# A change to a kernel

A Trainium2 kernel in raw Bass. Each change is traced through the code before it is run; then its result is given, and at the end why.

## The inputs

The reference program's inputs, by name, type and shape:

~~~text
x: float32 [4, 512, 128]
ctx_1024: float32 [4, 32, 128]
mask_BxSxS2_bf1: bool [4, 512, 32]
mask_BxS2_bf1: bool [4, 32]
mask_BxS2_ff1: float32 [4, 32]
L0_xattn_qkv_w: float32 [384, 128]
L0_xattn_qkv_b: float32 [384]
L0_xattn_sa_out_w: float32 [128, 128]
L0_xattn_sa_out_b: float32 [128]
L0_xattn_in_proj_w: float32 [384, 128]
L0_xattn_in_proj_b: float32 [384]
L0_xattn_mha_out_w: float32 [128, 128]
L0_xattn_mha_out_b: float32 [128]
L0_xattn_lin1_w: float32 [512, 128]
L0_xattn_lin1_b: float32 [512]
L0_xattn_lin2_w: float32 [128, 512]
L0_xattn_lin2_b: float32 [128]
L0_xattn_ln1_g: float32 [128]
L0_xattn_ln1_b: float32 [128]
L0_xattn_ln2_g: float32 [128]
L0_xattn_ln2_b: float32 [128]
L0_xattn_ln3_g: float32 [128]
L0_xattn_ln3_b: float32 [128]
L0_ffn_w_switch: float32 [128, 8]
L0_ffn_b_switch: float32 [8]
L0_ffn_w1: float32 [8, 128, 512]
L0_ffn_b1: float32 [8, 512]
L0_ffn_w2: float32 [8, 512, 128]
L0_ffn_b2: float32 [8, 128]
L1_xattn_Wq: float32 [128, 128]
L1_xattn_Wkv: float32 [128, 256]
L1_xattn_Wo: float32 [128, 128]
L1_ffn_slot_query: float32 [1, 16, 128]
L1_ffn_d_Wq: float32 [128, 128]
L1_ffn_d_Wk: float32 [128, 128]
L1_ffn_d_Wv: float32 [128, 128]
L1_ffn_d_Wo: float32 [128, 128]
L1_ffn_d_bq: float32 [128]
L1_ffn_d_bk: float32 [128]
L1_ffn_d_bv: float32 [128]
L1_ffn_d_bo: float32 [128]
L1_ffn_c_Wq: float32 [128, 128]
L1_ffn_c_Wk: float32 [128, 128]
L1_ffn_c_Wv: float32 [128, 128]
L1_ffn_c_Wo: float32 [128, 128]
L1_ffn_c_bq: float32 [128]
L1_ffn_c_bk: float32 [128]
L1_ffn_c_bv: float32 [128]
L1_ffn_c_bo: float32 [128]
L1_ffn_e_ln_g: float32 [16, 128]
L1_ffn_e_ln_b: float32 [16, 128]
L1_ffn_e_W1: float32 [16, 128, 512]
L1_ffn_e_b1: float32 [16, 512]
L1_ffn_e_Wg: float32 [16, 128, 512]
L1_ffn_e_bg: float32 [16, 512]
L1_ffn_e_W2: float32 [16, 512, 128]
L1_ffn_e_b2: float32 [16, 128]
L2_xattn_Wq: float32 [64, 128]
L2_xattn_Wk: float32 [64, 128]
L2_xattn_Wv: float32 [64, 128]
L2_xattn_Wout: float32 [128, 64]
L2_ffn_w_g: float32 [128, 8]
L2_ffn_c_fc: float32 [8, 128, 512]
L2_ffn_c_proj: float32 [8, 512, 128]
L3_xattn_wq: float32 [128, 128]
L3_xattn_bq: float32 [128]
L3_xattn_wk: float32 [128, 128]
L3_xattn_bk: float32 [128]
L3_xattn_wv: float32 [128, 128]
L3_xattn_bv: float32 [128]
L3_xattn_wo: float32 [128, 128]
L3_xattn_bo: float32 [128]
L3_ffn_router_w: float32 [8, 128]
L3_ffn_w1: float32 [8, 128, 256]
L3_ffn_b1: float32 [8, 256]
L3_ffn_w2: float32 [8, 256, 128]
L3_ffn_b2: float32 [8, 128]
~~~

## The kernel

This version passes the check below. Parts that the changes do not touch are left out, as marked.

~~~python
from contextlib import ExitStack
import numpy as np
import concourse.bass as bass
from concourse import mybir
ALU = mybir.AluOpType
# ... lines 6 to 11 stand in the diff
P = 128
B = 4
S = 512
D = 128
NK = 32
C = S // P
E = 8
# ... lines 19 to 21 left out
CAP0 = int(0.5 * B * S / E)
CAP2 = int(2 * 1.25 * B * S / E)
CAP2 += CAP2 % 2
SKIP = 1e6
BIG = 1e30
ATT = {
# ... lines 28 to 51 left out
SEQ1 = [("stats", "m0", "x"), ("scale", "xn"), ("turn", "xn", D, None, None), ("project", "L1q"), *attention("L1"),
        ("out", "L1o"),
        ("stats", "out", "x"), ("scale", "xn"), ("turn", "xn", D, None, "CB"), ("project", "Dk"), ("values",),
        ("dscore", 0), ("dscore", 1), ("dturn", 0), ("dturn", 1), ("daverage",)]
SEQ2 = [("project", "CBq"), *attention("CB"), ("out", "CBo"),
        ("stats", "out", "x"), ("scale", "xn"), ("turn", "xn", D, None, None), ("project", "L2q"), *attention("L2"),
# ... lines 58 to 63 stand in the diff
    for step in range(len(stages) + B - 1):
        for t in range(B):
            if 0 <= step - t < len(stages) and stages[step - t]:
# ... lines 67 to 82 left out
CONSTS = [("ident", 128), ("tri", 128), ("ones", 128), ("first", 8), ("base0", 8), ("base2", 8), ("tokid", 16), ("pos", 5)]
# ... lines 84 to 86 left out
def places(fields):
    at, out = 0, {}
    for name, n in fields:
        out[name] = (at, at + n)
        at += n
    return out, at
# ... lines 93 to 95 left out
CON_AT, CON_N = places(CONSTS)
NEG_AT, NEG_N = places(NEGS)
def constants():
    out = np.zeros((P, CON_N), np.float32)
    p = np.arange(P)
    out[:, slice(*CON_AT["ident"])] = np.eye(P)
# ... lines 102 to 109 stand in the diff
        h = np.arange(a["H"])
        out[:, slice(*CON_AT[n + "_dim"])] = (p[:, None] // a["dh"]) == h
        sel = np.zeros((P, a["G"], a["H"]), np.float32)
# ... lines 113 to 123 left out
def build(nc, ins, out):
    ctx = ExitStack()
    with ctx:
        def sb(name, shape, dt=F32):
            return ctx.enter_context(nc.sbuf_tensor(name, shape, dt))
# ... lines 129 to 131 left out
        def sem(name):
            return ctx.enter_context(nc.semaphore(name))
# ... lines 134 to 136 left out
        xs = r_[:, :].rearrange("p (a d) -> p a d", d=D + 1)
        xnR = under("xnR", [P, B, S])
        xn = sb("xn", [P, B * C, D])
# ... lines 140 to 188 left out
        mv = sb("mv", [P, B * C, 2])
        rstd = sb("rstd", [P, B * C])
# ... lines 191 to 199 left out
        m3r = sb("m3r", [1, B, NK], F32R)
        one_r = sb("one_r", [1, P], F32R)
        neg = sb("neg", [16, NEG_N], F32R)
# ... lines 203 to 212 stand in the diff
        slot = sb("slot", [P, 2 * B * C])
        have = sb("have", [P, 2 * B * C])
        wgt = sb("wgt", [P, 2 * B * C])
        to_slot = sb("to_slot", [P, 2 * B * C], U32)
        first_n = sb("first_n", [P, E])
# ... lines 218 to 243 left out
        tok_d = {"m0": nc.dram_tensor("tok0", (E * CAP0, D + 1), F32, kind="Internal").ap(),
                 "m2": nc.dram_tensor("tok2", (E * CAP2, D + 1), F32, kind="Internal").ap()}
        res_d = {"m0": nc.dram_tensor("res0", (B * S, D), F32, kind="Internal").ap(),
                 "m2": nc.dram_tensor("res2", (2 * B * S, D), F32, kind="Internal").ap()}
        ps = [ctx.enter_context(nc.psum_tensor(f"ps{i}", [P, 512], F32)) for i in range(8)]
# ... lines 249 to 258 left out
        idx_ready, sent = sem("idx_ready"), sem("sent")
# ... lines 260 to 266 left out
        stored = sem("stored")
        dve_chain, pool_chain = sem("dve_chain"), sem("pool_chain")
        negs, masks, minus_half, res_ready = sem("negs"), sem("masks"), sem("minus_half"), sem("res_ready")
        var_ready, rstd_ready = tile_sems("var_ready"), tile_sems("rstd_ready")
        tok_ready, turned, xT_ready = sem("tok_ready"), sem("turned"), sem("xT_ready")
        qR_ready = sem("qR_ready")
        proj_mm, proj_ready = sem("proj_mm"), sem("proj_ready")
        out_mm = sem("out_mm")
        kv_rep, k_mm, k_sb, v_mm, v_sb, kv_ready = (sem(n) for n in ("kv_rep", "k_mm", "k_sb", "v_mm", "v_sb", "kv_ready"))
        s_mm, s_max = tile_sems("s_mm"), tile_sems("s_max")
        m_turned, mT_ready = sem("m_turned"), sem("mT_ready")
        blk_mm, blk_sb = tile_sems("blk_mm"), tile_sems("blk_sb")
        av_mm = sem("av_mm")
        h_mm, h_act, y_mm, y_used = sem("h_mm"), sem("h_act"), sem("y_mm"), sem("y_used")
        lg_mm, oh_ready, cum_mm = sem("lg_mm"), sem("oh_ready"), sem("cum_mm")
        gate_e, gate_ep, gate_ready, gT_mm, gT_sb, gb_mm = (sem(n) for n in ("gate_e", "gate_ep", "gate_ready", "gT_mm", "gT_sb", "gb_mm"))
# ... lines 283 to 292 stand in the diff
            lo, hi = COL_AT[name]
            return col[:, lo + i:lo + i + (n or 1)]
        def ROW(name):
            return row[:, slice(*ROW_AT[name])]
        def K(name):
            return con[:, slice(*CON_AT[name])]
        ident = K("ident")
        def bc(ap, shape, axes):
            for i in axes:
                ap = ap.unsqueeze(i)
            return ap.to_broadcast(shape)
# ... lines 304 to 311 left out
        PLACED = {"m0": dict(cap=CAP0, eg=4, ranks=1), "m2": dict(cap=CAP2, eg=1, ranks=2)}
# ... lines 313 to 329 left out
        def _(sp):
# ... lines 331 to 389 left out
            for b in range(B):
                rows = slice(b * SLOTS, (b + 1) * SLOTS)
                sp.dma_start(eb1[rows, :], ins["eb1"]).then_inc(ld_eb, 16)
                sp.dma_start(ebg[rows, :], ins["ebg"]).then_inc(ld_eb, 16)
            for q in range(SLOT_BUFS, SE):
                sp.wait_ge(ey_use, q - SLOT_BUFS + 1)
                slot_load(q)
            sp.wait_ge(ey_use, SE)
# ... lines 398 to 402 left out
                sp.dma_start(out[t].rearrange("(c p) d -> p c d", p=P), x[:, C * t:C * t + C, :]).then_inc(stored, 16)
            sp.wait_ge(stored, 16 * B)
# ... lines 405 to 411 stand in the diff
            wr = {k: W(k) for k in ("wr0", "wr2", "wr3")}
# ... lines 413 to 420 stand in the diff
                return stage
            def project(name):
                k = n["turn"] - 1
                n["proj"] += 1
                w = wq[name]
                width = w.shape[1]
                def stage(t):
                    pe.wait_ge(xT_ready, 4 * k + t + 1)
                    mm(ps[2 * t + 1][0:width, :], w, xT[:, t, :], start=True, stop=True).then_inc(proj_mm, 1)
                return stage
            def out_tokens(name):
                w = wout[name]
                width = w.shape[0]
                k = n["proj" if name == "L0so" else "turn"] - 1
                def stage(t):
                    if name == "L0so":
                        pe.wait_ge(proj_ready, 4 * k + t + 1)
                    else:
                        pe.wait_ge(xT_ready, 4 * k + t + 1)
                    src, bank = (qT, 0) if name == "L0so" else (xT, 1)
                    for c in range(C):
                        last = mm(ps[2 * t + bank][:, cols(c)], src[0:width, t, cols(c)], w, start=True, stop=True)
                    last.then_inc(out_mm, 1)
                return stage
            def up(f):
                k, blk = n["turn"] - 1, n["blk"]
                n["blk"] += 1
                def stage(t):
                    if f == 0:
                        pe.wait_ge(xT_ready, 4 * k + t + 1)
                        pe.wait_ge(ld_w2, 32)
                    if f >= 2:
                        pe.wait_ge(blk_sb[t], blk - 1)
                    mm(ps[2 * t + 1 - f % 2][:, :], W("L0l1")[:, cols(f)], xT[:, t, :], start=True, stop=True).then_inc(blk_mm[t], 1)
# ... lines 455 to 457 left out
                def stage(t):
                    pe.wait_ge(blk_sb[t], blk)
                    for c in range(C):
                        for f in range(4):
                            last = mm(ps[2 * t + 1][:, cols(c)], big[:, f, t, cols(c)], W("L0l2")[:, cols(f)], start=f == 0, stop=f == 3)
                    last.then_inc(out_mm, 1)
# ... lines 464 to 487 left out
            def maxima(name):
                H, smax = ATT[name]["H"], n["smax"]
                def stage(t):
                    pe.wait_ge(s_max[t], smax)
                    for c in range(C):
                        last = nc.tensor.transpose(ps[2 * t][0:H, cols(c)], mx[:, C * t + c, 0:H], ident)
                    last.then_inc(m_turned, 1)
                n["att"] += 1
                return stage
            def prob(name, g):
                a = ATT[name]
                RB, H, PD = (a[i] for i in ("RB", "H", "PD"))
                att, blk = n["att"] - 1, n["blk"]
                n["blk"] += 1
                def stage(t):
                    if g == 0:
                        pe.wait_ge(mT_ready, 4 * att + t + 1)
# ... lines 505 to 507 left out
                    if g >= 2:
                        pe.wait_ge(blk_sb[t], blk - 1)
# ... lines 510 to 513 left out
                    mm(o, neg[0:H, NEG_AT[name][0] + g * RB:NEG_AT[name][0] + (g + 1) * RB], mT[0:H, t, :], start=False, stop=True).then_inc(blk_mm[t], 1)
                return stage
            def average(name):
                a = ATT[name]
# ... lines 518 to 523 stand in the diff
                        o = ps[2 * t + c // 2][:, (c % 2) * wd:(c % 2 + 1) * wd]
                        for g in range(G):
                            last = mm(o, big[0:RB, g, t, cols(c)], VB[name][0:RB, t, g, 0:wd], start=g == 0, stop=g == G - 1)
                    last.then_inc(av_mm, 1)
# ... lines 528 to 530 left out
                def stage(t):
                    pe.wait_ge(xT_ready, 4 * k + t + 1)
                    for c in range(C):
                        last = mm(ps[2 * t + 1][:, c * E:(c + 1) * E], xT[:, t, cols(c)], wr[name], start=True, stop=True)
                    last.then_inc(lg_mm, 1)
# ... lines 536 to 538 left out
                def stage(t):
                    pe.wait_ge(xT_ready, 4 * k + t + 1)
                    for c in range(C):
                        last = mm(ps[2 * t][:, cols(c)], xT[:, t, cols(c)], W("Dv"), start=True, stop=True)
                    last.then_inc(dv_mm, 1)
                return stage
            def dscore(g):
                proj = n["proj"] - 1
                def stage(t):
                    if g == 0:
                        pe.wait_ge(proj_ready, 4 * proj + t + 1)
                    else:
                        pe.wait_ge(dv_sb, t + 1)
                    mm(ps[2 * t + 1 - g][:, :], qblk[:, 8 * g:8 * g + 8, :].rearrange("p h s -> p (h s)"), qT[:, t, :],
                       start=True, stop=True).then_inc(blk_mm[t], 1)
                n["blk"] += 1
                return stage
            def dturn(g):
                def stage(t):
                    pe.wait_ge(dnorm[t], g + 1)
                    for c in range(C):
                        last = nc.tensor.transpose(ps[2 * t + 1 - g][:, cols(c)], big[:, g, t, cols(c)], ident)
                    last.then_inc(dp_mm[t], 1)
                return stage
            def daverage():
                def stage(t):
                    pe.wait_ge(dp_sb[t], 2)
                    o = ps[2 * t][:, 0:2 * P]
                    for c in range(C):
                        last = mm(o, r[:, C * t + c, :], probs_T(t, c), start=c == 0, stop=c == C - 1)
                    last.then_inc(da_mm, 1)
                return stage
            make = dict(turn=turn, project=project, out=out_tokens, up=up, down=down, score=score, maxima=maxima, prob=prob,
                        average=average, router=router, values=values, dscore=dscore, dturn=dturn, daverage=daverage)
            def prepare(name, keys):
# ... lines 574 to 576 left out
                mm(ps[0][0:a["PD"], 0:B * a["nk"]], W(name + "k"), keys, start=True, stop=True).then_inc(k_mm, 1)
                wv = W("L0mv") if name == "L0" else W(name + "v")
                for b in range(B):
                    last = mm(ps[1][0:a["RB"], b * a["PD"]:(b + 1) * a["PD"]], rep[:, b, 0:a["RB"]], wv,
                              start=True, stop=True)
# ... lines 582 to 599 stand in the diff
                for att in prepares:
                    prepare(att, keys_in)
                g0, h0 = n["g"], n["h"]
                pe.wait_ge(loaded, 32 * E)
                def turn_group(g):
                    done = sum(1 for q in range(g + 1) if q % 2 == g % 2) + sum(1 for q in range(g0) if q % 2 == g % 2)
                    pe.wait_ge(g_ld[g % 2], 16 * done)
# ... lines 607 to 646 left out
            def mixture(w, F, loaded, bias):
                FC = F // P
# ... lines 649 to 683 left out
            def slot_experts():
# ... lines 685 to 707 left out
                for e in range(SE):
# ... lines 709 to 715 left out
                    elif j % 3 == 2:
                        last.then_inc(ey_use, 1)
                pe.wait_ge(oT_rows, 1)
                nc.tensor.transpose(ps[7][:, 0:rows], orow[:, :], ident[0:rows, 0:rows]).then_inc(oT_mm, 1)
                pe.wait_ge(oT_ready, 1)
# ... lines 721 to 729 left out
            placed("m2", 1, ld_m2, None, ["L3"])
            wavefront(make, SEQ3)
            mixture(w3, 256, ld_m3, b2m3)
# ... lines 733 to 739 stand in the diff
                if fold:
                    n["fold"] += 1
                def stage(t):
                    act.wait_ge(turned, 4 * k + t + 1)
                    if affine:
                        A(xT[:, t, :], ps[2 * t][:, :], ACT.Identity, bias=V("b" + affine), scale=V("g" + affine)).then_inc(xT_ready, 1)
                    else:
                        A(xT[0:width, t, :], ps[2 * t][0:width, :], ACT.Identity).then_inc(xT_ready, 1)
                return stage
            def project(name):
                k, fold = n["proj"], n["fold"]
                n["proj"] += 1
                bias = {"L0v": "L0bv", "L0q": "L0bq", "Dk": "Dbk", "CBq": "CBbq", "L3q": "L3bq"}.get(name)
                width = 64 if name == "L2q" else D
                def stage(t):
                    act.wait_ge(proj_mm, 4 * k + t + 1)
                    A(qT[0:width, t, :], ps[2 * t + 1][0:width, :], ACT.Identity, bias=V(bias) if bias else 0.0).then_inc(proj_ready, 1)
                    if name in ("L0q", "L1q", "CBq", "L2q", "L3q"):
                        if fold:
                            act.wait_ge(res_ready, 4 * (fold - 1) + t + 1)
                        A(qR[0:width, t, :], ps[2 * t + 1][0:width, :], ACT.Identity,
                          bias=V(bias) if bias else 0.0).then_inc(qR_ready, 1)
                return stage
            def prob(name, g):
                a = ATT[name]
                RB = a["RB"]
                blk = n["blk"]
                n["blk"] += 1
                def stage(t):
                    act.wait_ge(blk_mm[t], blk + 1)
                    if name in ("L2", "L3"):
                        act.wait_ge(masks, 1)
                    bias = m2c[:, t:t + 1] if name == "L2" else m3c[:, t:t + 1] if name == "L3" else 0.0
                    A(big[0:RB, g, t, :], ps[2 * t + 1 - g % 2][0:RB, :], ACT.Exp, bias=bias, scale=a["scale"]).then_inc(blk_sb[t], 1)
                return stage
            def up(f):
                blk = n["blk"]
                n["blk"] += 1
                def stage(t):
                    act.wait_ge(blk_mm[t], blk + 1)
                    A(big[:, f, t, :], ps[2 * t + 1 - f % 2][:, :], ACT.Relu, bias=V("L0bl1", f)).then_inc(blk_sb[t], 1)
                return stage
            def dscore(g):
                blk = n["blk"]
                n["blk"] += 1
                def stage(t):
                    act.wait_ge(dmax[t], g + 1)
                    A(big[:, g, t, :], ps[2 * t + 1 - g][:, :], ACT.Exp, bias=dm[:, t, g:g + 1],
                      scale=ATT["CB"]["scale"], accum_out=dsum[:, t, g:g + 1]).then_inc(blk_sb[t], 1)
                return stage
            def dturn(g):
                def stage(t):
# ... lines 792 to 801 stand in the diff
                for e in range(E):
                    if e >= 2:
                        act.wait_ge(gy_mm, k * E + e - 1)
                    for f in range(4):
                        for j in range(a["pieces"]):
                            u = n["h"] - units0[name]
                            act.wait_ge(h_mm, n["h"] + 1)
                            A(hid[:, e % 2, f, j * a["N"]:(j + 1) * a["N"]], ps[2 + u % 4][:, 0:a["N"]], fn,
                              bias=V(bias, e * 4 + f) if bias else 0.0).then_inc(h_act, 1)
                            n["h"] += 1
            def mixture(F, fn, bias):
                FC = F // P
                for t in range(B):
                    act.wait_ge(gT_mm, t + 1)
                    A(gateT[:, t, :], ps[2 * t][0:E, :], ACT.Identity).then_inc(gT_sb, 1)
                for i in range(E * B):
                    e, t = divmod(i, B)
                    for f in range(FC):
# ... lines 820 to 822 left out
                        A(big[:, f, i % B, :], ps[(i * FC + f) % 6][:, :], fn,
                          bias=V(bias, e * FC + f)).then_inc(h_act, 1)
# ... lines 825 to 829 left out
            act.wait_ge(e_h, 1)
            A(eu, uu, ACT.Exp, scale=-1.0)
            A(eg, gg, ACT.Exp, scale=-1.0).then_inc(e_exp, 1)
# ... lines 833 to 835 left out
            wavefront(make, SEQ3)
            chances()
            mixture(256, ACT.Gelu, "m3b1")
# ... lines 839 to 845 stand in the diff
                i.then_inc(dve_chain, 1)
                dve.wait_ge(dve_chain, n["chain"])
            def chunks(t):
                return slice(C * t, C * t + C)
            def stats(added, dst):
                n["norm"] += 1
                fold, out_k = n["fold"], n["out"]
# ... lines 853 to 855 left out
                def stage(t):
                    tt = chunks(t)
                    if fold:
                        dve.wait_ge(res_ready, 4 * (fold - 1) + t + 1)
# ... lines 860 to 870 left out
                    i.then_inc(var_ready[t], 1)
                return stage
            def scale(where):
                k = n["norm"]
                src = r if (where == "xn" and k in (2, 3)) or where == "x3" else x
# ... lines 876 to 882 stand in the diff
                        tt = chunks(t)
                        link(i)
                        link(v.tensor_tensor(xn[:, tt, :], xn[:, tt, :], bc(ROW("g3"), [P, C, D], [1]), ALU.mult))
# ... lines 886 to 891 left out
            def turn(src, width, affine, fold):
# ... lines 893 to 895 left out
            def score(name, u):
# ... lines 897 to 899 left out
                smax = n["smax"]
                def stage(t):
                    dve.wait_ge(s_mm[t], smax)
                    c0 = C * t + u * cpu
                    src = ps[2 * t + u % 2][:, 0:cpu * R].rearrange("p (c h k) -> p c h k", c=cpu, h=H)
                    if name == "L1":
# ... lines 906 to 908 left out
                        src = msc[:, :, :, :]
                    v.tensor_reduce(mx[:, c0:c0 + cpu, 0:H], src, AX.X, ALU.max).then_inc(s_max[t], 1)
                return stage
            def maxima(name):
                H, att, fold = ATT[name]["H"], n["att"], n["fold"]
                n["att"] += 1
                def stage(t):
                    if fold:
                        dve.wait_ge(res_ready, 4 * (fold - 1) + t + 1)
                    dve.wait_ge(m_turned, 4 * att + t + 1)
                    v.tensor_copy(mT[0:H, t, :], ps[2 * t][0:H, :]).then_inc(mT_ready, 1)
# ... lines 920 to 941 left out
                def stage(t):
                    dve.wait_ge(lg_mm, 4 * k + t + 1)
                    s_ = ps[2 * t + 1][:, 0:C * E].rearrange("p (c e) -> p c e", e=E)
                    if name == "wr0":
                        link(v.tensor_tensor(lg[:, chunks(t), :], s_, bc(ROW("sw_b"), [P, C, E], [1]), ALU.add))
                    else:
                        link(v.tensor_copy(lg[:, chunks(t), :], s_))
                return stage
            def values():
                def stage(t):
                    dve.wait_ge(dv_mm, t + 1)
                    v.tensor_copy(r[:, chunks(t), :], ps[2 * t][:, :].rearrange("p (c d) -> p c d", c=C)).then_inc(dv_sb, 1)
# ... lines 954 to 956 left out
                def stage(t):
                    dve.wait_ge(blk_mm[t], blk + 1)
                    link(v.tensor_reduce(dm[:, t, g:g + 1], ps[2 * t + 1 - g][:, :], AX.X, ALU.max))
                    v.tensor_scalar(dm[:, t, g:g + 1], dm[:, t, g:g + 1], -ATT["CB"]["scale"], None, ALU.mult).then_inc(dmax[t], 1)
# ... lines 961 to 963 left out
                def stage(t):
                    dve.wait_ge(blk_sb[t], dblk0 + g + 1)
                    link(v.reciprocal(drs[:, t, g:g + 1], dsum[:, t, g:g + 1]))
                    v.tensor_scalar(big[:, g, t, :], big[:, g, t, :], drs[:, t, g:g + 1], None, ALU.mult).then_inc(dnorm[t], 1)
                return stage
            def daverage():
                def stage(t):
                    dve.wait_ge(da_mm, t + 1)
                    link(v.tensor_tensor(pair[:, :, :], ps[2 * t][:, 0:2 * P].rearrange("p (h s) -> p h s", h=SE),
                                         bc(K("CB_dim"), [P, SE, SLOTS], [2]), ALU.mult))
                    a_ = attT[:, SLOTS * t:SLOTS * (t + 1)]
                    link(v.tensor_reduce(a_, pair[:, :, :].rearrange("p h s -> p s h"), AX.X, ALU.add))
                    v.tensor_scalar(a_, a_, V("Dbv"), None, ALU.add).then_inc(att_ready, 1)
                return stage
            make = dict(stats=stats, scale=scale, turn=turn, score=score, maxima=maxima, average=average, router=router,
                        values=values, dscore=dscore, dturn=dturn, daverage=daverage)
            def prepared(name):
# ... lines 981 to 996 left out
                if b:
                    v.tensor_tensor(o, i_, bc(ROW(b)[0:RB, :], [RB, B, PD], [1]), ALU.add).then_inc(v_sb, 1)
                else:
# ... lines 1000 to 1048 stand in the diff
                g0 = 0 if name == "m0" else PLACED["m0"]["groups"]
                def group(g):
                    dve.wait_ge(gT_m, g0 + g + 1)
# ... lines 1052 to 1077 left out
            def fetched(name, t):
                ranks = PLACED[name]["ranks"]
# ... lines 1080 to 1092 left out
            def experts():
                for i in range(E * B):
# ... lines 1095 to 1098 left out
                    for c in range(C):
                        last = v.scalar_tensor_tensor(out=x[:, C * t + c, :], in0=ps[6 + i % 2][:, cols(c)],
                                                      scalar=gate[:, C * t + c, e:e + 1], in1=x[:, C * t + c, :],
                                                      op0=ALU.mult, op1=ALU.add)
                    last.then_inc(y_used, 1)
            dve.wait_ge(ld_c, 64)
# ... lines 1105 to 1113 stand in the diff
                i = v.scalar_tensor_tensor(out=x[:, c, :], in0=xs[:, c, 0:D], scalar=drop[:, c:c + 1], in1=x[:, c, :],
                                           op0=ALU.mult, op1=ALU.add)
            link(i)
            dve.wait_ge(dq_mm, 1)
            link(v.tensor_scalar(dqT[:, :], ps[2][:, 0:SLOTS], V("Dbq"), None, ALU.add))
            v.tensor_tensor(qblk[:, :, :], bc(dqT[:, :], [P, SE, SLOTS], [1]), bc(K("CB_dim"), [P, SE, SLOTS], [2]),
                            ALU.mult).then_inc(qblk_ready, 1)
# ... lines 1121 to 1126 left out
            v.tensor_copy(one_r[:, :], K("ones")[0:1, :])
# ... lines 1128 to 1156 left out
            dve.wait_ge(e_exp, 1)
# ... lines 1158 to 1161 left out
            v.tensor_tensor(uu, uu, eu, ALU.mult).then_inc(e_act, 1)
            dve.wait_ge(uT_mm, 1)
            dve.wait_ge(uTm_zero, 1)
# ... lines 1165 to 1167 left out
            i.then_inc(uT_ready, 1)
            dve.wait_ge(ey_use, SE)
            link(v.tensor_tensor(orow[:, :], orow[:, :], ps[5][0:nr, 0:D], ALU.add))
            v.tensor_tensor(orow[:, :], orow[:, :], eb2[:, :], ALU.add).then_inc(oT_rows, 1)
            dve.wait_ge(oT_mm, 1)
# ... lines 1173 to 1187 stand in the diff
            link(v.tensor_reduce(wgt[:, :], gb[:, :, :], AX.X, ALU.add))
# ... lines 1189 to 1201 stand in the diff
            v.tensor_tensor(gate[:, :, :], lg2[:, :, :], bc(gs[:, :], [P, nb, E], [2]), ALU.mult).then_inc(gate_ready, 1)
            dve.wait_ge(gate_ready, 1)
            add_bias_rows()
            experts()
# ... lines 1206 to 1212 stand in the diff
                pool.wait_ge(pool_chain, n["chain"])
            def rstd_of(rows, t, width, done):
                tt = slice(C * t, C * t + width)
                link(g_.tensor_scalar(rstd[0:rows, tt], mv[0:rows, tt, 1], EPS, None, ALU.add))
                g_.tensor_tensor(rstd[0:rows, tt], rstd[0:rows, tt], half[0:rows, 0:width], ALU.pow).then_inc(done, 1)
            def stats(added, dst):
                n["norm"] += 1
# ... lines 1220 to 1234 stand in the diff
                        g_.tensor_tensor(x[:, tt, :], x[:, tt, :], over(ROW("b3")), ALU.add)
                        i = g_.tensor_tensor(r[:, tt, :], xn[:, tt, :], over(ROW("so_b")), ALU.add)
                    elif fold in ("mo", "l2"):
                        link(g_.tensor_tensor(r[:, tt, :], xn[:, tt, :], over(ROW("g" + affine)), ALU.mult))
                        i = g_.tensor_tensor(r[:, tt, :], r[:, tt, :], over(ROW("b" + affine)), ALU.add)
                    else:
# ... lines 1241 to 1247 stand in the diff
                if k >= 1:
                    pool.wait_ge(v_mm, k)
                g_.tensor_copy(rep[:, :, 0:a["RB"]].rearrange("p b (h k) -> p b h k", h=a["hb"]),
                               bc(keys, [P, B, a["hb"], a["nk"]], [2])).then_inc(kv_rep, 1)
            def by_heads(name):
# ... lines 1253 to 1265 left out
                for b in range(B):
                    for g in range(G):
                        g_.tensor_tensor(VB[name][0:RB, b, g, 0:PD].rearrange("p (h d) -> p h d", h=H),
                                         vr[0:RB, b, 0:PD].rearrange("p (h d) -> p h d", h=H),
# ... lines 1270 to 1284 stand in the diff
                    pool.wait_ge(gy_sb, seen * E + e + 1)
                    for b in range(a["nb"]):
                        at = (40 if seen else 0) + e * a["nb"] + b
                        g_.indirect_dma_start(out=res_d[name], out_offset=bass.IndirectOffsetOnAxis(ap=dest[:, at:at + 1], axis=0),
                                              in_=ysb[:, e % 2, cols(b)], in_offset=None, bounds_check=a["ranks"] * B * S - 1,
                                              oob_is_err=False).then_inc(gy_st[e % 2], 16)
            heads_in = keys_in.rearrange("p (b k) -> p b k", b=B)
            g_.memset(zero[:, 0:D], 0.0)
            g_.memset(zero[:, D:D + 1], SKIP).then_inc(zeroed, 1)
            g_.memset(half[:, :], -0.5).then_inc(minus_half, 1)
            pool.wait_ge(minus_half, 1)
            pool.wait_ge(ld_c, 64)
            repeat("L0", heads_in)
            g_.tensor_tensor(ROW("b1"), ROW("b1"), ROW("mo_b"), ALU.add)
            link(g_.tensor_tensor(ROW("b2"), ROW("b2"), ROW("l2_b"), ALU.add))
# ... lines 1300 to 1306 stand in the diff
            deliver("m0", 0)
            wavefront(make, SEQ1)
            pool.wait_ge(turned, 4 * TURNS_TO_SLOTS)
            g_.memset(hTm[:, :], 0.0).then_inc(hTm_zero, 1)
# ... lines 1311 to 1313 left out
            g_.memset(uTm[:, :, :], 0.0).then_inc(uTm_zero, 1)
            pool.wait_ge(oT_ready, 1)
            repeat("CB", oT[:, :, :])
# ... lines 1317 to 1323 stand in the diff
            wavefront(make, SEQ3)
def kernel(**inputs):
# ... lines 1326 to 1390 left out
~~~

## The check

Each version is built for the chip and then run in the instruction-level simulator with its race detector on. The run must end, and the outputs must be finite and agree with the reference within bounds. A version can fail by a data race, a semaphore race, a deadlock, NaN or inf, wrong values, a read of memory that it has not written, or a refusal by the build. The simulator fills memory that was never written with NaN and refuses most reads of bytes that still belong to an earlier tile.

## Change 1, to the kernel above

~~~diff
--- before.py
+++ after.py
@@ -6,6 +6,7 @@
 ACT = mybir.ActivationFunctionType
 AX = mybir.AxisListType
 F32 = mybir.dt.float32
+BF16 = mybir.dt.bfloat16
 F32R = mybir.dt.float32r
 U8 = mybir.dt.uint8
 U32 = mybir.dt.uint32
@@ -58,6 +59,8 @@
         ("out", "L2o"), ("stats", "out", "x"), ("scale", "xs"), ("turn", "xs", D, None, None), ("router", "wr2")]
 SEQ3 = [("stats", "m2", "x"), ("scale", "xn"), ("turn", "xn", D, None, "L3"), ("project", "L3q"), *attention("L3"),
         ("out", "L3o"), ("stats", "out", "x"), ("scale", "xn"), ("turn", "xn", D, None, None), ("router", "wr3")]
+NORM_X3 = 4
+ACT_SHARE = 2
 TURNS_TO_SLOTS = sum(q[0] == "turn" for q in SEQ0 + SEQ1)
 def wavefront(make, seq):
     stages = [make[name](*how) if name in make else None for name, *how in seq]
@@ -102,8 +105,8 @@
     out[:, slice(*CON_AT["tri"])] = p[:, None] <= p[None, :]
     out[:, slice(*CON_AT["ones"])] = 1.0
     out[:, slice(*CON_AT["first"])] = E - np.arange(E)
-    out[:, slice(*CON_AT["base0"])] = CAP0 * np.arange(E) - 1
-    out[:, slice(*CON_AT["base2"])] = CAP2 * np.arange(E) - 1
+    out[:, slice(*CON_AT["base0"])] = CAP0 * np.arange(E) - 1 - SKIP
+    out[:, slice(*CON_AT["base2"])] = CAP2 * np.arange(E) - 1 - SKIP
     out[:, slice(*CON_AT["tokid"])] = p[:, None] + P * np.arange(B * C)
     out[:, slice(*CON_AT["pos"])] = p[:, None] + P * np.arange(5)
     for n, a in ATT.items():
@@ -203,10 +206,13 @@
         rep2 = sb("rep2", [NK, 2, NK])
         lg = sb("lg", [P, B * C, E])
         lg2 = sb("lg2", [P, B * C, E])
-        ga = sb("ga", [P, 2 * B * C, E])
+        ga = sb("ga", [P, B * C, E])
         gb = sb("gb", [P, 2 * B * C, E])
-        gt = sb("gt", [P, 2 * B * C, E])
-        oh = sb("oh", [P, 2 * B * C, E])
+        gt = sb("gt", [P, B * C, E])
+        oh = sb("oh", [P, 2 * B * C, E], BF16)
+        tri = sb("tri", [P, P], BF16)
+        ones = sb("ones", [P, P], BF16)
+        negmean = sb("negmean", [P, B * C])
         gm = sb("gm", [P, B * C])
         gs = sb("gs", [P, B * C])
         gate = sb("gate", [P, B * C, E])
@@ -283,10 +289,11 @@
         dq_mm, qblk_ready, dv_mm, dv_sb, da_mm, att_ready = (
             sem(n) for n in ("dq_mm", "qblk_ready", "dv_mm", "dv_sb", "da_mm", "att_ready"))
         dmax, dnorm, dp_mm, dp_sb = (tile_sems(n) for n in ("dmax", "dnorm", "dp_mm", "dp_sb"))
+        nm_ready, tok_act = sem("nm_ready"), sem("tok_act")
         o_var, o_rstd = sem("o_var"), sem("o_rstd")
-        do_mm, h_rows, hT_mm, hTm_zero, hT_ready, e_mm, e_h, e_exp, e_act, uT_mm, uTm_zero, uT_ready, ey_use, ey_mm, oT_rows, oT_mm, oT_ready, ld_eb = (
+        do_mm, h_rows, hT_mm, hTm_zero, hT_ready, e_mm, e_h, e_exp, e_act, uT_mm, uTm_zero, uT_ready, ey_use, oT_rows, oT_mm, oT_ready, ld_eb = (
             sem(n) for n in ("do_mm", "h_rows", "hT_mm", "hTm_zero", "hT_ready", "e_mm", "e_h", "e_exp", "e_act", "uT_mm",
-                             "uTm_zero", "uT_ready", "ey_use", "ey_mm", "oT_rows", "oT_mm", "oT_ready", "ld_eb"))
+                             "uTm_zero", "uT_ready", "ey_use", "oT_rows", "oT_mm", "oT_ready", "ld_eb"))
         def W(name):
             return sq[:, slice(*SQ_AT[name])]
         def V(name, i=0, n=None):
@@ -405,7 +412,7 @@
         @block.tensor
         def _(pe):
             mm = nc.tensor.matmul
-            n = dict(turn=0, proj=0, smax=0, att=0, blk=0, oh=0, g=0, h=0, d=0)
+            n = dict(turn=0, proj=0, smax=0, att=0, blk=0, oh=0, g=0, h=0, normed=0, after_average=0)
             source = {"xn": xn, "xs": xs}
             wq = {"L0v": W("L0v"), "L0q": W("L0q"), "L1q": W("L1q"), "Dk": W("Dk"), "CBq": W("CBq"), "L2q": W("L2q"), "L3q": W("L3q")}
             wout = {"L0so": W("L0so"), "L0o": W("L0o"), "L1o": W("L1o"), "CBo": W("CBo"), "L2o": wout2[:, :], "L3o": W("L3o")}
@@ -413,8 +420,14 @@
             def turn(src, width, affine, fold):
                 k = n["turn"]
                 n["turn"] += 1
+                normed = n["normed"] if width == D and not n["after_average"] else None
+                if normed is not None:
+                    n["normed"] += 1
+                n["after_average"] = 0
                 def stage(t):
                     pe.wait_ge(tok_ready, 4 * k + t + 1)
+                    if normed is not None:
+                        pe.wait_ge(tok_act, 4 * normed + t + 1)
                     for c in range(C):
                         last = nc.tensor.transpose(ps[2 * t][0:width, cols(c)], source[src][:, C * t + c, 0:width], ident)
                     last.then_inc(turned, 1)
@@ -518,6 +531,7 @@
                 RB, G = a["RB"], a["G"]
                 wd = a["PD"] + a["H"]
                 blk = n["blk"]
+                n["after_average"] = 1
                 def stage(t):
                     pe.wait_ge(blk_sb[t], blk)
                     for c in range(C):
@@ -582,18 +596,28 @@
                 last.then_inc(v_mm, 1)
                 pe.wait_ge(k_sb, k + 1)
                 pe.wait_ge(v_sb, k + 1)
-            def counts(ranks):
+            def counts(q):
                 n["oh"] += 1
-                pe.wait_ge(oh_ready, n["oh"])
-                m = ranks * B * C * E
-                chosen = oh[:, :, :].rearrange("p a b -> p (a b)")[:, 0:m]
-                mm(ps[0][:, 0:m], K("tri"), chosen, start=True, stop=True)
-                mm(ps[2][:, 0:m], K("ones"), chosen, start=True, stop=True).then_inc(cum_mm, 1)
+                nb = B * C
+                if q == 0:
+                    pe.wait_ge(oh_ready, n["oh"])
+                    o = ps[0][:, 0:nb * E]
+                else:
+                    for c in range(nb):
+                        mm(ps[2][:, 0:(nb + 1) * E], ones[:, :], bc(oh[:, c, :], [P, nb + 1, E], [1]), start=c == 0, stop=False)
+                    pe.wait_ge(oh_ready, n["oh"])
+                    o = ps[2][:, E:(nb + 1) * E]
+                mm(o, tri[:, :], oh[:, q * nb:(q + 1) * nb, :].rearrange("p a b -> p (a b)"), start=q == 0, stop=False)
+                for c in range(nb - 1):
+                    last = mm(o[:, (c + 1) * E:], ones[:, :], bc(oh[:, q * nb + c, :], [P, nb - 1 - c, E], [1]),
+                              start=False, stop=c == nb - 2)
+                last.then_inc(cum_mm, 1)
             def placed(name, k, loaded, bias, prepares):
                 a = PLACED[name]
                 nb, gb, eg, N = a["nb"], a["gb"], a["eg"], a["N"]
-                counts(a["ranks"])
-                pe.wait_ge(idx_ready, k + 1)
+                for q in range(a["ranks"]):
+                    counts(q)
+                pe.wait_ge(idx_ready, 1 if k == 0 else 3)
                 if name == "m0":
                     mm(ps[2][:, 0:SLOTS], W("Dq"), V("sqT", 0, SLOTS), start=True, stop=True).then_inc(dq_mm, 1)
                     pe.wait_ge(qblk_ready, 1)
@@ -733,7 +757,7 @@
         @block.scalar
         def _(act):
             A = nc.scalar.activation
-            n = dict(turn=0, proj=0, blk=0, h=0, moe=0, fold=0)
+            n = dict(turn=0, proj=0, blk=0, h=0, moe=0, fold=0, norm=0, scale=0)
             def turn(src, width, affine, fold):
                 k = n["turn"]
                 n["turn"] += 1
@@ -792,10 +816,26 @@
                     act.wait_ge(dp_mm[t], g + 1)
                     A(big[:, 2 + g, t, :], ps[2 * t + 1 - g][:, :], ACT.Identity).then_inc(dp_sb[t], 1)
                 return stage
-            make = dict(turn=turn, project=project, prob=prob, up=up, dscore=dscore, dturn=dturn)
+            def stats(added, dst):
+                n["norm"] += 1
+                return None
+            def scale(where):
+                if where == "x3":
+                    return None
+                k, norm = n["scale"], n["norm"]
+                n["scale"] += 1
+                src = r if norm in (2, 3) else x
+                dst = {"xn": xn, "xs": xs}[where]
+                def stage(t):
+                    act.wait_ge(nm_ready, 4 * k + t + 1)
+                    for c in range(C * t + C - ACT_SHARE, C * t + C):
+                        last = A(dst[:, c, 0:D], src[:, c, :], ACT.Identity, bias=negmean[:, c:c + 1], scale=rstd[:, c:c + 1])
+                    last.then_inc(tok_act, 1)
+                return stage
+            make = dict(stats=stats, scale=scale, turn=turn, project=project, prob=prob, up=up, dscore=dscore, dturn=dturn)
             def chances():
                 act.wait_ge(gate_e, n["moe"] + 1)
-                A(ga[:, 0:B * C, :], gb[:, 0:B * C, :], ACT.Exp).then_inc(gate_ep, 1)
+                A(ga[:, :, :], ga[:, :, :], ACT.Exp).then_inc(gate_ep, 1)
                 n["moe"] += 1
             def placed(name, k, fn, bias):
                 a = PLACED[name]
@@ -839,7 +879,7 @@
         @block.vector
         def _(dve):
             v = nc.vector
-            n = dict(chain=0, out=0, smax=0, att=0, lg=0, norm=0, fold=0, two=0)
+            n = dict(chain=0, out=0, smax=0, att=0, lg=0, norm=0, fold=0, two=0, oh=0)
             nb = B * C
             def link(i):
                 n["chain"] += 1
@@ -876,7 +916,7 @@
                 dst = {"xn": xn, "xs": xs, "x3": xn}[where]
                 def stage(t):
                     dve.wait_ge(rstd_ready[t], k)
-                    for c in range(C):
+                    for c in range(C if where == "x3" else C - ACT_SHARE):
                         i = v.tensor_scalar(dst[:, C * t + c, 0:D], src[:, C * t + c, :], mv[:, C * t + c, 0:1],
                                             rstd[:, C * t + c:C * t + c + 1], ALU.subtract, ALU.mult)
                     if where == "x3":
@@ -1000,49 +1040,29 @@
                     v.tensor_copy(o, i_).then_inc(v_sb, 1)
             def first_largest(src, dst):
                 link(v.tensor_reduce(gm[:, :], src, AX.X, ALU.max))
-                link(v.tensor_tensor(ga[:, 0:nb, :], src, bc(gm[:, :], [P, nb, E], [2]), ALU.is_equal))
-                link(v.tensor_tensor(ga[:, 0:nb, :], ga[:, 0:nb, :], bc(K("first"), [P, nb, E], [1]), ALU.mult))
-                link(v.tensor_reduce(gs[:, :], ga[:, 0:nb, :], AX.X, ALU.max))
-                return v.tensor_tensor(dst, ga[:, 0:nb, :], bc(gs[:, :], [P, nb, E], [2]), ALU.is_equal)
-            def two_largest():
-                link(first_largest(lg[:, :, :], oh[:, 0:nb, :]))
-                link(v.scalar_tensor_tensor(out=lg2[:, :, :], in0=oh[:, 0:nb, :], scalar=-BIG, in1=lg[:, :, :],
-                                            op0=ALU.mult, op1=ALU.add))
-                v.tensor_tensor(gb[:, 0:nb, :], lg[:, :, :], bc(gm[:, :], [P, nb, E], [2]), ALU.subtract).then_inc(gate_e, 1)
+                link(v.tensor_tensor(gt[:, :, :], src, bc(gm[:, :], [P, nb, E], [2]), ALU.is_equal))
+                link(v.tensor_tensor(gt[:, :, :], gt[:, :, :], bc(K("first"), [P, nb, E], [1]), ALU.mult))
+                link(v.tensor_reduce(gs[:, :], gt[:, :, :], AX.X, ALU.max))
+                v.tensor_tensor(dst, gt[:, :, :], bc(gs[:, :], [P, nb, E], [2]), ALU.is_equal).then_inc(oh_ready, 1)
+                n["oh"] += 1
+                dve.wait_ge(oh_ready, n["oh"])
+            def second_largest():
+                v.scalar_tensor_tensor(out=lg2[:, :, :], in0=oh[:, 0:nb, :], scalar=-BIG, in1=lg[:, :, :],
+                                       op0=ALU.mult, op1=ALU.add)
+                v.tensor_tensor(ga[:, :, :], lg[:, :, :], bc(gm[:, :], [P, nb, E], [2]), ALU.subtract).then_inc(gate_e, 1)
                 n["two"] += 1
-                dve.wait_ge(gate_e, n["two"])
-                return first_largest2(lg2[:, :, :], oh[:, nb:2 * nb, :])
-            def first_largest2(src, dst):
-                link(v.tensor_reduce(gm[:, :], src, AX.X, ALU.max))
-                link(v.tensor_tensor(gt[:, 0:nb, :], src, bc(gm[:, :], [P, nb, E], [2]), ALU.is_equal))
-                link(v.tensor_tensor(gt[:, 0:nb, :], gt[:, 0:nb, :], bc(K("first"), [P, nb, E], [1]), ALU.mult))
-                link(v.tensor_reduce(gs[:, :], gt[:, 0:nb, :], AX.X, ALU.max))
-                return v.tensor_tensor(dst, gt[:, 0:nb, :], bc(gs[:, :], [P, nb, E], [2]), ALU.is_equal)
-            def places(m, capacity, base, k_):
-                k = m * nb
-                mine = lambda ap: ap[:, 0:k, :]
-                counted = lambda q: ps[q][:, 0:k * E].rearrange("p (c e) -> p c e", e=E)
-                dve.wait_ge(cum_mm, k_ + 1)
-                link(v.tensor_copy(mine(gt[:, :, :]), counted(2)))
-                cur, nxt, s = gt, ga, 1
-                while s < k:
-                    v.tensor_copy(nxt[:, 0:s, :], cur[:, 0:s, :])
-                    link(v.tensor_tensor(nxt[:, s:k, :], cur[:, s:k, :], cur[:, 0:k - s, :], ALU.add))
-                    cur, nxt = nxt, cur
-                    s *= 2
-                v.tensor_copy(first_n[:, :], cur[:, nb - 1, :])
-                link(v.tensor_tensor(mine(nxt[:, :, :]), mine(cur[:, :, :]), counted(2), ALU.subtract))
-                link(v.tensor_tensor(mine(nxt[:, :, :]), mine(nxt[:, :, :]), counted(0), ALU.add))
-                v.scalar_tensor_tensor(out=mine(gb[:, :, :]), in0=mine(nxt[:, :, :]), scalar=float(capacity), in1=mine(oh[:, :, :]),
+            def places(q, capacity, base, done):
+                kk = slice(nb * q, nb * q + nb)
+                counted = ps[2 * q][:, q * E:(q + nb) * E].rearrange("p (c e) -> p c e", e=E)
+                dve.wait_ge(cum_mm, done)
+                if q:
+                    v.tensor_copy(first_n[:, :], ps[2][:, 0:E])
+                v.scalar_tensor_tensor(out=gb[:, kk, :], in0=counted, scalar=float(capacity), in1=oh[:, kk, :],
                                        op0=ALU.is_le, op1=ALU.mult)
-                link(v.tensor_tensor(mine(cur[:, :, :]), mine(nxt[:, :, :]), bc(K(base), [P, k, E], [1]), ALU.add))
-                link(v.tensor_tensor(mine(cur[:, :, :]), mine(cur[:, :, :]), mine(oh[:, :, :]), ALU.mult))
-                v.tensor_reduce(slot[:, 0:k], mine(cur[:, :, :]), AX.X, ALU.add)
-                link(v.tensor_reduce(have[:, 0:k], mine(gb[:, :, :]), AX.X, ALU.add))
-                link(v.scalar_tensor_tensor(out=slot[:, 0:k], in0=have[:, 0:k], scalar=-SKIP, in1=slot[:, 0:k],
-                                            op0=ALU.mult, op1=ALU.add))
-                link(v.tensor_scalar(to_slot[:, 0:k], slot[:, 0:k], SKIP, None, ALU.add))
-                v.tensor_copy(gm[:, 0:1], first_n[:, 0:1]).then_inc(idx_ready, 1)
+                link(v.tensor_tensor(gt[:, :, :], counted, bc(K(base), [P, nb, E], [1]), ALU.add))
+                link(v.tensor_tensor(gt[:, :, :], gt[:, :, :], gb[:, kk, :], ALU.mult))
+                link(v.tensor_reduce(slot[:, kk], gt[:, :, :], AX.X, ALU.add))
+                v.tensor_scalar(to_slot[:, kk], slot[:, kk], SKIP, None, ALU.add).then_inc(idx_ready, 1)
             def evacuate(name, k):
                 a = PLACED[name]
                 nb_, gb_, eg = a["nb"], a["gb"], a["eg"]
@@ -1105,9 +1125,12 @@
             dve.wait_ge(ld_x, 16)
             prepared("L0")
             v.tensor_copy(neg[:, :], neg_in).then_inc(negs, 1)
+            v.tensor_copy(tri[:, :], K("tri"))
+            v.tensor_copy(ones[:, :], K("ones"))
             wavefront(make, SEQ0)
-            first_largest(lg[:, :, :], oh[:, 0:nb, :]).then_inc(oh_ready, 1)
-            places(1, CAP0, "base0", 0)
+            first_largest(lg[:, :, :], oh[:, 0:nb, :])
+            places(0, CAP0, "base0", 1)
+            link(v.tensor_reduce(have[:, 0:nb], gb[:, 0:nb, :], AX.X, ALU.add))
             link(v.tensor_scalar(drop[:, :], have[:, 0:nb], -1.0, 1.0, ALU.mult, ALU.add))
             link(v.tensor_copy(wgt[:, 0:nb], have[:, 0:nb]))
             for c in range(nb):
@@ -1173,15 +1196,19 @@
             v.tensor_copy(oT[:, :, :], ps[7][:, 0:nr].rearrange("p (b s) -> p b s", b=B)).then_inc(oT_ready, 1)
             prepared("CB")
             wavefront(make, SEQ2)
-            link(two_largest())
+            first_largest(lg[:, :, :], oh[:, 0:nb, :])
+            second_largest()
+            places(0, CAP2, "base2", 2)
+            dve.wait_ge(gate_e, n["two"])
+            dve.wait_ge(idx_ready, 2)
+            first_largest(lg2[:, :, :], oh[:, nb:2 * nb, :])
             link(v.tensor_tensor(lg2[:, :, :], oh[:, 0:nb, :], oh[:, nb:2 * nb, :], ALU.add))
             dve.wait_ge(gate_ep, 1)
-            link(v.tensor_tensor(lg2[:, :, :], lg2[:, :, :], ga[:, 0:nb, :], ALU.mult))
+            places(1, CAP2, "base2", 3)
+            link(v.tensor_tensor(lg2[:, :, :], lg2[:, :, :], ga[:, :, :], ALU.mult))
             link(v.tensor_reduce(gs[:, :], lg2[:, :, :], AX.X, ALU.add))
             link(v.reciprocal(gs[:, :], gs[:, :]))
-            v.tensor_tensor(lg2[:, :, :], lg2[:, :, :], bc(gs[:, :], [P, nb, E], [2]), ALU.mult).then_inc(oh_ready, 1)
-            dve.wait_ge(oh_ready, 2)
-            places(2, CAP2, "base2", 1)
+            link(v.tensor_tensor(lg2[:, :, :], lg2[:, :, :], bc(gs[:, :], [P, nb, E], [2]), ALU.mult))
             for k in range(2):
                 kk = slice(nb * k, nb * (k + 1))
                 link(v.tensor_tensor(gb[:, kk, :], gb[:, kk, :], lg2[:, :, :], ALU.mult))
@@ -1189,13 +1216,16 @@
             prepared("L3")
             evacuate("m2", 1)
             wavefront(make, SEQ3)
-            link(two_largest())
+            first_largest(lg[:, :, :], oh[:, 0:nb, :])
+            second_largest()
+            dve.wait_ge(gate_e, n["two"])
+            first_largest(lg2[:, :, :], oh[:, nb:2 * nb, :])
             link(v.tensor_tensor(lg2[:, :, :], oh[:, 0:nb, :], oh[:, nb:2 * nb, :], ALU.add))
             dve.wait_ge(gate_ep, 2)
-            link(v.tensor_reduce(gs[:, :], ga[:, 0:nb, :], AX.X, ALU.add))
+            link(v.tensor_reduce(gs[:, :], ga[:, :, :], AX.X, ALU.add))
             link(v.reciprocal(gs[:, :], gs[:, :]))
-            link(v.tensor_tensor(ga[:, 0:nb, :], ga[:, 0:nb, :], bc(gs[:, :], [P, nb, E], [2]), ALU.mult))
-            link(v.tensor_tensor(lg2[:, :, :], lg2[:, :, :], ga[:, 0:nb, :], ALU.mult))
+            link(v.tensor_tensor(ga[:, :, :], ga[:, :, :], bc(gs[:, :], [P, nb, E], [2]), ALU.mult))
+            link(v.tensor_tensor(lg2[:, :, :], lg2[:, :, :], ga[:, :, :], ALU.mult))
             link(v.tensor_reduce(gs[:, :], lg2[:, :, :], AX.X, ALU.add))
             link(v.tensor_scalar(gs[:, :], gs[:, :], 1e-9, None, ALU.add))
             link(v.reciprocal(gs[:, :], gs[:, :]))
@@ -1206,7 +1236,7 @@
         @block.gpsimd
         def _(pool):
             g_ = nc.gpsimd
-            n = dict(norm=0, chain=0, turn=0, fold=0)
+            n = dict(norm=0, chain=0, turn=0, scale=0)
             def link(i):
                 n["chain"] += 1
                 i.then_inc(pool_chain, 1)
@@ -1220,15 +1250,23 @@
                 k = n["norm"]
                 def stage(t):
                     pool.wait_ge(var_ready[t], k)
+                    tt = slice(C * t, C * t + C)
+                    if k != NORM_X3:
+                        g_.tensor_scalar(negmean[:, tt], mv[:, tt, 0], -1.0, None, ALU.mult)
                     rstd_of(P, t, C, rstd_ready[t])
+                    if k != NORM_X3:
+                        pool.wait_ge(rstd_ready[t], k)
+                        g_.tensor_tensor(negmean[:, tt], negmean[:, tt], rstd[:, tt], ALU.mult).then_inc(nm_ready, 1)
                 return stage
             def turn(src, width, affine, fold):
                 k = n["turn"]
                 n["turn"] += 1
+                normed = n["scale"] - 1
                 if not fold:
                     return None
                 def stage(t):
                     pool.wait_ge(tok_ready, 4 * k + t + 1)
+                    pool.wait_ge(tok_act, 4 * normed + t + 1)
                     tt = slice(C * t, C * t + C)
                     over = lambda ap: bc(ap, [P, C, D], [1])
                     if fold == "so":
@@ -1241,7 +1279,10 @@
                         i = g_.tensor_tensor(x[:, tt, :], x[:, tt, :], over(ROW(fold + "ob")), ALU.add)
                     i.then_inc(res_ready, 1)
                 return stage
-            make = dict(stats=stats, turn=turn)
+            def scale(where):
+                n["scale"] += where != "x3"
+                return None
+            make = dict(stats=stats, scale=scale, turn=turn)
             def repeat(name, keys):
                 a = ATT[name]
                 k = KV[name]
@@ -1270,15 +1311,17 @@
                                          bc(sel[:, g, :], [RB, H, dh], [2]), ALU.mult)
                 i = g_.tensor_copy(VB[name][0:RB, :, :, PD:PD + H], bc(sel, [RB, B, G, H], [1]))
                 i.then_inc(kv_ready, 1)
-            def send(name, seen):
+            def send(name):
                 a = PLACED[name]
                 last_row = E * a["cap"] - 1
-                pool.wait_ge(idx_ready, seen + 1)
                 pool.wait_ge(cleared, 64)
-                for j in range(a["ranks"] * B * C):
-                    g_.indirect_dma_start(out=tok_d[name], out_offset=bass.IndirectOffsetOnAxis(ap=to_slot[:, j:j + 1], axis=0),
-                                          in_=xs[:, j % (B * C), :], in_offset=None, bounds_check=last_row,
-                                          oob_is_err=False).then_inc(sent, 16)
+                for q in range(a["ranks"]):
+                    pool.wait_ge(idx_ready, 1 if name == "m0" else 2 + q)
+                    for c in range(B * C):
+                        j = B * C * q + c
+                        g_.indirect_dma_start(out=tok_d[name], out_offset=bass.IndirectOffsetOnAxis(ap=to_slot[:, j:j + 1], axis=0),
+                                              in_=xs[:, c, :], in_offset=None, bounds_check=last_row,
+                                              oob_is_err=False).then_inc(sent, 16)
             def deliver(name, seen):
                 a = PLACED[name]
                 for e in range(E):
@@ -1300,7 +1343,7 @@
             by_heads("L0")
             repeat("L1", heads_in)
             wavefront(make, SEQ0)
-            send("m0", 0)
+            send("m0")
             by_heads("L1")
             repeat("L2", heads_in)
             by_heads("L2")
@@ -1317,7 +1360,7 @@
             by_heads("CB")
             repeat("L3", heads_in)
             wavefront(make, SEQ2)
-            send("m2", 1)
+            send("m2")
             pool.wait_ge(sent, 16 * 3 * B * C)
             by_heads("L3")
             deliver("m2", 1)
~~~

### Trace

1. Hunks in order.
- BF16 is added, with `NORM_X3 = 4` and `ACT_SHARE = 2`. The `base0` and `base2` constants drop by SKIP.
- `ga` and `gt` are halved, and `oh` becomes bf16. `tri`, `ones` and `negmean` are new.
- Semaphores `nm_ready` and `tok_act` are new, and `ey_mm` goes.
- PE: `turn` also waits on `tok_act`. `average` sets a flag. `counts(q)` accumulates the prefix sum in ps[0] or ps[2], and `placed` waits for `idx_ready` 1 or 3.
- ACT: it normalizes two of four chunks, and `chances` works in `ga`.
- DVE: it scales two chunks. `first_largest`, `second_largest` and `places(q)` are rewritten, along with their callers.
- Pool: it makes `negmean`, counts scales, waits on `tok_act`, and sends one rank at a time.

2. Space. `ga`, `gt` and `oh` each lose 512 bytes per partition. `tri` and `ones` add 256 each and `negmean` 64. The total shrinks. Semaphores rise by one net; their total cannot be formed because declarations are left out. No printed line uses `ey_mm`.

3. Prefix arithmetic, q=0. nb=16, so `o = ps[0][:, 0:128]`. The `tri` matmul starts the group over all 128 columns. Trip c=0 adds chunk 0's totals to columns 8:128 (15 copies); c=7 adds to 64:128 (8 copies); c=14 adds to 120:128 (1 copy). Chunk j gets its inclusive count plus the totals of chunks 0..j-1, which is what the doubling scan gave. Values 0 and 1 are exact in bf16, and sums stay in fp32. Most columns never see `stop=True`; the Trainium skill's PSUM page says `last_mm` has no observable effect on hardware, so there the values read are complete.

4. q=1. Sixteen `ones` matmuls fill `ps[2][:, 0:136]`, start only at c=0, so all 17 groups of 8 hold rank 0 totals. Then `tri` has `start=q == 0`, false, and adds onto 8:136. `counted` reads `ps[2][:, 8:136]`, matching `q * E:(q + nb) * E`, and `first_n` reads 0:8, the rank 0 totals. Does the early part read `oh` too soon? It reads `oh[:, c, :]` with c<16, and q=0 has already waited for that first choice. Each output is one bank. The moving operand repeats by a zero step in a free dimension, with partitions still in dim 0.

5. Do PE writes collide with readers of ps[0] or ps[2]? The router before `counts` waits `xT_ready` for every tile, which follows ACT's read of ps[2t]; router logits lie in odd banks. While DVE reads ps[0] in `places(0)`, PE writes only ps[2]. PE reuses these banks after `idx_ready` 1 or 3, which the last DVE reader's successor increments. No collision appears.

6. Slot arithmetic. A kept choice gives count + base - 1 - 1000000, multiplied by `gb` = 1; all others give 0. The reduced `slot` plus SKIP is the row, or 1000000 when dropped, out of bounds and skipped. These integers are below 2^24, hence exact. The constant's shift replaces the former `have` times -SKIP. The m0 path computes `have` from `gb`. Whether left-out lines read `have` for m2, or `first_n` for m0, cannot be told; printed m2 weights come from `gb`.

7. Counts of semaphores.
- `oh_ready`: m0 gives 1, m2 gives 2 and 3, SEQ3 gives 4 and 5. PE waits 1, 2, 3.
- `cum_mm`: PE gives 1, 2, 3; DVE waits `done` = 1, 2, 3.
- `idx_ready`: 1, 2, 3; Pool waits 1, then `2 + q` = 2 and 3.
- `sent`: 16 + 32 DMAs, matching `16 * 3 * B * C`.
PE's second count needs DVE's second choice, which needs only `cum_mm` 2, given earlier. No cycle.

8. Scratch on DVE. `ga` is written before `gate_e`, and ACT exponentiates it in place. `first_largest` now uses `gt`, so nothing touches `ga` until `gate_ep`. `gm` is reread by the subtraction into `ga`; DVE waits `gate_e` before overwriting `gm`. `gt` is read last by the comparison that increments `oh_ready`, and DVE waits that. `gb` in `places` has no wait of its own, but three linked instructions follow: the link on the `gt` addition completes after `gb` on the in-order engine before the product reads it. `oh` is rewritten for m2 after `cum_mm` 1 and for SEQ3 after `cum_mm` 3. `tri` and `ones` precede the first `oh_ready`.

9. ACT share. Tile t=0: DVE chunks 0,1 and ACT chunks 2,3; t=3: 12,13 and 14,15. ACT computes x*rstd + (-mean*rstd), the same value. Pool writes -mean, then rstd (with a link between its two operations), waits `rstd_ready[t]` >= k, multiplies, then increments `nm_ready`. The producer and consumer use the same partitions, so the skill's warning about different Q7 cores does not bite. Per-partition bias and scale are legal ACT operands.

10. Which source? ACT takes r at norms 2 and 3, as DVE does; "x3" returns None on ACT and Pool skips `negmean` at norm 4. Is norm 4 really x3? SEQ0 is left out; DVE's r for k in (2,3) and for "x3" fits norms 1, 2, 3, then x3, then the one into `xs`.

11. Numbering of `tok_act`. PE counts a D-wide turn not directly after `average`. SEQ1 prints scale-turn twice with `attention` between; SEQ2's L2 and xs, and SEQ3's two, likewise match one scale each. If attention's turn comes after `average`, the flag excludes it once and is cleared. If x3 had its own D-wide turn, PE would wait one scale too far; SEQ0's lines are left out, though Pool's "so", "mo" and "l2" folds attach naturally to norms 1 to 3. Wavefront steps keep increments ordered: printed stats stages lie more than four stages apart, so t=3 of one precedes t=0 of the next.

12. Overwrites against ACT's reads. Before the next `var_ready` after an "out", DVE's stats needs `out_mm`, behind a turn which needed `tok_act`; so `negmean`, `rstd`, r and x are free when rewritten. Pool's fold changes x only after its own `tok_act` wait. The slot norm reuses `rstd` after `turned` reaches all SEQ0 and SEQ1 turns. DVE's reads of `xs` for `drop` and Pool's sends follow router logits, hence the turn and ACT's writes. ACT's new `xs` in SEQ2 follows `var_ready` from DVE and Pool's `nm_ready`, after Pool's m0 delivery.

13. Could ACT's extra stages block? Each depends on Pool's stats at the preceding wavefront step, while PE and Pool turns depend on ACT's preceding step. All engines walk steps in one order, so dependencies point backwards.

14. No printed fault remains. The riskiest access is PE's transpose of ACT's chunks, closed by `pe.wait_ge(tok_act, 4 * normed + t + 1)`; its residual risk is the unseen SEQ0 numbering. The forecast is a pass.

Verdict before the run: it passes the check (chance of passing: 82 in 100).

### Result

The version failed with a data race.

~~~text
RaceCondition: Single-core race (core 0)
WRITE(r) without proper synchronization with prior op READ(r) which is DVE instruction #194, but this WRITE is only synchronized with DVE instructions through #193.
Prior Instruction I-4001 : DVE TensorScalarPtr wait:S[rstd_ready1]>=4 out=[dt.float32@xn_set+512:[[2048, 128], [1, 128]]] in=[dt.float32@r_set+512:[[2064, 128], [1, 128]], dt.float32@mv_set+8:[[32, 128], [1, 1]], dt.float32@rstd_set+4:[[16, 128], [1, 1]]] op0=AluOpType.subtract reverse0=False op1=AluOpType.mult reverse1=False apply_transpose=False is_tensor_scalar_addr=False is_scalar_tensor_tensor=False is_tensor_tensor_scan=False negate_second_output=False 
Current Instruction I-2982 : ACT Activation out=[dt.float32@r_set+387:[[2064, 128], [1, 128]]] in=[dt.float32@x_set+384:[[2048, 128], [1, 128]], dt.float32@negmean_set+3:[[16, 128], [1, 1]], dt.float32@rstd_set+3:[[16, 128], [1, 1]], 0] func=ActivationFunctionType.Identity  update:S[tok_act]++1
~~~

## Trying a fix

The WRITE is ACT's `xs` chunk 3: `r_set+387` is 3 * 129, covering 387..514. The READ is DVE #194, the "x3" scale of tile 1, whose `r` chunk 4 starts at 512. Both are views of one buffer, with rows of 129 and 128, so ACT's last chunk of tile t spills into tile t+1 for t=0..2. ACT waits only for `nm_ready`, whose `var_ready[0]` likely comes from the tile 0 stats just before #194, because the wavefront visits tile 0 first. The change's move of `xs` chunks to ACT lost the order that DVE's program order gave together with the `link(i)` wait after the x3 reads. ACT must wait until DVE's own `xs` share of tile t is done, which follows "x3" of tile t+1. `tok_ready`, likely incremented there, supplies this. Guarding `where == "xs"` covers SEQ2 too; `xn` has the same pitch as `r`.

~~~diff
--- before.py
+++ after.py
@@ -823,5 +823,5 @@
                 if where == "x3":
                     return None
-                k, norm = n["scale"], n["norm"]
+                k, norm, turns = n["scale"], n["norm"], n["turn"]
                 n["scale"] += 1
                 src = r if norm in (2, 3) else x
@@ -829,4 +829,6 @@
                 def stage(t):
                     act.wait_ge(nm_ready, 4 * k + t + 1)
+                    if where == "xs":
+                        act.wait_ge(tok_ready, 4 * turns + t + 1)
                     for c in range(C * t + C - ACT_SHARE, C * t + C):
                         last = A(dst[:, c, 0:D], src[:, c, :], ACT.Identity, bias=negmean[:, c:c + 1], scale=rstd[:, c:c + 1])
~~~

The new wait puts ACT's `xs` writes after every DVE read of `r` that the old in-order DVE writes followed. At the scale, `n["turn"]` is the index of the coming turn, so the count equals the one PE waits for. DVE's share needs nothing from ACT's, so no cycle arises, and no space or semaphore is added. The risks are the left-out `tok_ready` increment and a further overlap that this race hid; a pass is more likely than not. Chance of passing: 82 in 100.

The patched version passed the check.

The run confirms that the added waits remove the race; the patched version was not run on a chip. They rest on a left-out `tok_ready` increment, likely in DVE's scale stage. The patch cures the fault but adds more order than needed: ACT's `xs` share now follows DVE's share of the same tile, giving up that overlap, also for t=3, which spills into no tile, and in SEQ2, where no printed line needs it.

## Why change 1 failed

A wait on one tile's semaphore protects only what its increment follows. The views `xs = r_[:, :].rearrange("p (a d) -> p a d", d=D + 1)` and `r` cross tile borders, so a write to one tile also needs an order after the next tile's readers. Before the change DVE both read `r` and wrote all of `xs`, and its own queue, with the `link(i)` wait after the x3 reads, gave that order.

A chip could be harmed (not run): the Trainium skill's architecture overview says unsynchronized engines on the same memory are a real hazard.

The trace in hindsight. Step 12 went wrong. Its "r and x are free when rewritten" weighs only ACT's reads, and it checks ACT's `xs` writes only against later readers of `xs` and, for SEQ2, Pool's m0 delivery; it names no reader of `r` in another tile. It never asked which bytes `xs` occupies, although the view with `d=D + 1` is printed. Step 10 had even placed x3, which reads `r`, directly before the norm into `xs`.

Comparing the end of a tile's last `xs` chunk with the start of the next tile's `r` would have exposed the crossing. The loop `for t in range(B)` inside `for step` would then have shown tile 0 a stage ahead.

Step 12's general premise, that the next stats waits behind a turn which needed `tok_act`, does not protect here: "x3" produces no `tok_act`, and the endangered read is DVE's, of another tile. Step 9 compared values and semaphores per tile but not the order that DVE's queue, with its `link` waits, had given the moved writes. Step 14's "No printed fault remains" and its choice of PE's transpose as the riskiest access fall with step 12.

To carry over. When writes move from one engine to another, compute the byte range of the destination, including views of another pitch over a shared buffer, and find an order, through one wait or a chain of them, behind every earlier reader or writer of those bytes that the old engine's queue and waits had kept ahead, those of other tiles included.
